# A change to a kernel

A Trainium2 kernel in raw Bass. Each change is traced through the code before it is run; then its result is given, and at the end why.

## The inputs

From the reference program:

~~~python
kernel_name = 'mk_xattn_seq_d1_seqx_r2_9a43aa'
~~~

The reference program's inputs, by name, type and shape:

~~~text
x: float32 [8, 512, 1024]
ctx_2048: float32 [8, 512, 1024]
mask_Bx1xSxS2_ff0: float32 [8, 1, 512, 512]
L0_xattn_Wq: float32 [1024, 1024]
L0_xattn_bq: float32 [1024]
L0_xattn_Wk: float32 [1024, 256]
L0_xattn_bk: float32 [256]
L0_xattn_Wv: float32 [1024, 256]
L0_xattn_bv: float32 [256]
L0_xattn_Wo: float32 [1024, 1024]
L0_xattn_bo: float32 [1024]
L0_xattn_gamma: float32 [1024]
L0_xattn_beta: float32 [1024]
~~~

## The kernel

This version passes the check below. Parts that the changes do not touch are left out, as marked.

~~~python
from contextlib import ExitStack
import concourse.bass as bass
from concourse import mybir
F32 = mybir.dt.float32
F32R = mybir.dt.float32r
ALU = mybir.AluOpType
# ... lines 7 to 28 stand in the diff
        put(-0.5, "load_stack")
# ... lines 30 to 39 stand in the diff
        for j in range(2):
            put(1.3 + j, "v_turn", j)
            put(2.2 + j, "v_out", j)
        for st in (2, 3):
            put(6.6 + 2 * (st - 2), "mask_turn", st)
            put(7.6 + 2 * (st - 2), "mask_out", st)
    if g == 7 and more:
        put(-0.7, "load_mask")
        for st in (0, 1):
            put(14.6 + 4 * st, "mask_turn", st)
# ... lines 50 to 57 stand in the diff
            x = first + gap * d
# ... lines 59 to 76 stand in the diff
    if last and g == 5:
        put(3.5, "recip", 0)
    return [e for _, _, e in sorted(at, key=lambda x: (x[0], x[1]))]
def prologue():
    at = []
    for src in range(2):
        at += [("x_load", src, 0), ("x_load", src, 1)]
        for d in range(8):
            at.append(("x_turn", src, d))
            if d + 2 < 8:
                at.append(("x_load", src, d + 2))
            at += [("x_hi", src, d), ("x_lo", src, d)]
        if src == 0:
# ... lines 90 to 99 stand in the diff
                at += [("mask_turn", m - 5), ("mask_out", m - 5)]
            if m >= 7:
                at += [("p1", i) for i in range(4 * (m - 7), min(4 * (m - 6), 16))]
            if m == 10:
                at += [("shift_neg",), ("shift_turn",), ("shift_out",)]
    return at
def attention_kernel(nc, x, ctx, mask, wq, bq, wk, bk, wv, bv, wo, bo, gamma, beta, out):
    B, L, D = x.shape
    S = ctx.shape[1]
    KV = wk.shape[1]
    HD = 32
    NG = KV // HD
    GH = D // KV
    KD = D // P
    LT, ST = L // P, S // P
    SCALE = float(HD) ** -0.5
    EPS = 1e-6
    NB = B
    assert (L, S, GH * HD, NG, KD) == (512, 512, P, 8, 8)
    STEPS = [timeline(g, True, False) for g in range(NG)]
    LAST = [timeline(g, False, True) for g in range(NG)]
    FIRST = prologue()
# ... lines 122 to 133 left out
        for g, step in enumerate(steps):
# ... lines 135 to 146 left out
    def use0(t, key):
        return FIRST0.index(key) + 1 if isinstance(t, int) and t < 0 else 20 * (t + 1) + BODY0.index(key) + 1
# ... lines 149 to 153 left out
    with ExitStack() as stack:
        def sb(name, shape, dt, where=stack):
            return where.enter_context(nc.sbuf_tensor(name, shape, dt))
        def sem(name):
            return stack.enter_context(nc.semaphore(name))
        def dram(name, shape, dt):
            return nc.dram_tensor(name, shape, dt, kind="Internal").ap()
        q_hi_d = dram("q_hi_d", [NB * NG, P, L], F32)
        q_lo_d = dram("q_lo_d", [NB * NG, P, L], F32)
        k_hi_d = dram("k_hi_d", [NB * 2, P, S], F32)
        k_lo_d = dram("k_lo_d", [NB * 2, P, S], F32)
        o_d = dram("o_d", [NB * NG, P, L], F32)
        r_d = dram("r_d", [NB * NG, GH, L], F32)
        ri_d = dram("ri_d", [NB * NG, GH, L], F32)
        w_hi = sb("w_hi", [P, KD, D + 2 * KV], F32R)
        w_lo = sb("w_lo", [P, KD, D + 2 * KV], F32R)
        xT_hi = sb("xT_hi", [P, KD, L], F32R)
        xT_lo = sb("xT_lo", [P, KD, L], F32R)
        x_raw = sb("x_raw", [P, 2, L], F32)
        ident = sb("ident", [P, P], F32)
        ones = sb("ones", [P, HD], F32)
        bq_c = sb("bq_c", [P, NG], F32)
        bq_s = sb("bq_s", [P, NG], F32)
        bkv_c = sb("bkv_c", [P, 4], F32)
        eps_c = sb("eps_c", [P, 1], F32)
# ... lines 179 to 185 stand in the diff
                return sb(name, shape, dt, first_part)
            mask_l = sb1("mask_l", [P, LT, S], F32)
            mask_s = sb1("mask_s", [P, ST, L], F32)
            probs = sb1("probs", [P, 8, L], F32)
# ... lines 190 to 200 stand in the diff
        y_sb = sb("y_sb", [P, 2, D], F32)
        z_sb = sb("z_sb", [P, 2, D], F32)
        bo_b = sb("bo_b", [P, D], F32)
        gamma_b = sb("gamma_b", [P, D], F32)
        beta_b = sb("beta_b", [P, D], F32)
        stats = sb("stats", [P, 2, 6], F32)
        mean_var = sb("mean_var", [P, 2], F32)
        std = sb("std", [P, 1], F32)
        rstd = sb("rstd", [P, 1], F32)
        bank = [stack.enter_context(nc.psum_tensor(f"bank{i}", [P, 512], F32)) for i in range(8)]
        S1, S2, O_ps, R_ps, C = bank[0:2], bank[2:4], bank[4], bank[5], bank[6:8]
        Y = bank[0:4]
        consts_ready = sem("consts_ready")
        biases_in = sem("biases_in")
        bias_scaled = sem("bias_scaled")
        w_in = [sem(f"w_in{i}") for i in range(8)]
        w_hi_done, w_lo_done = sem("w_hi_done"), sem("w_lo_done")
# ... lines 218 to 225 stand in the diff
        p1_done, max_done = sem("p1_done"), sem("max_done")
        neg_hi, neg_lo = sem("neg_hi"), sem("neg_lo")
# ... lines 228 to 234 stand in the diff
        rows_in = sem("rows_in")
        o_in = [sem(f"o_in{i}") for i in range(4)]
        normed, on_hi, on_lo = sem("normed"), sem("on_hi"), sem("on_lo")
        res_in = [sem("res_in0"), sem("res_in1")]
        res_bo = sem("res_bo")
        y_full, y_added = sem("y_full"), sem("y_added")
# ... lines 241 to 257 stand in the diff
            for g in range(NG):
                for e in STEPS[g]:
                    do(0, g, e)
            with eng.Fori(1, NB - 1) as t:
                for g in range(NG):
                    for e in STEPS[g]:
                        do(t, g, e)
            for g in range(NG):
                for e in LAST[g]:
# ... lines 267 to 272 stand in the diff
            if d >= 2:
                return use_c(t, d % 2, ("x_turn", src, d - 2))
            if src == 1:
                return use_c(t, d % 2, ("x_turn", 0, d + 6))
            if isinstance(t, int) and t < 0:
                return 0
            return use_c(t - 1, d % 2, ("x_turn", 1, d + 6))
        def mask_use(t, st):
            if st < 2:
                return use1(t - 1, ("mask_turn", st))
            return use1(t, ("mask_turn", st))
        def w_place(n):
            return (n // 2, (n % 2) * 512) if n < 16 else (n - 16, D)
        def rows_of(a, part):
            cut = NG * (NB - 1)
            r = (a[0:cut] if part == 0 else a[cut:NG * NB]).rearrange("g h l -> (g h l)")
# ... lines 289 to 295 left out
        def _(sp):
# ... lines 297 to 302 left out
            for k, n in enumerate(order):
                if k >= 8:
                    sp.wait_ge(w_lo_done, k - 7)
                for cols, src in w_piece(n):
                    sp.dma_start(probs[:, k % 8, cols], src).then_inc(w_in[k % 8], 16)
                if k == 0:
                    with nc.allow_non_contiguous_dma(reason="bias columns, once"):
                        sp.dma_start(bq_c[:, :], bq.rearrange("(g p) -> p g", p=P)).then_inc(biases_in, 16)
                        sp.dma_start(bkv_c[:, 0:2], bk.rearrange("(g p) -> p g", p=P)).then_inc(biases_in, 16)
                        sp.dma_start(bkv_c[:, 2:4], bv.rearrange("(g p) -> p g", p=P)).then_inc(biases_in, 16)
            def do(t, g, e):
                kind = e[0]
                if kind == "x_load":
                    src, d = e[1], e[2]
                    before = use_of_turn(t, src, d)
                    wait(sp, c_full[d % 2], before)
                    dram_in = (ctx, x)[src][t + 1].rearrange("(a p) d -> p a d", p=P)[:, :, d * P:(d + 1) * P]
                    sp.dma_start(x_raw[:, d % 2, :].rearrange("p (a d) -> p a d", a=LT), dram_in)\
                      .then_inc(x_in[d % 2], 16)
                elif kind == "load_mask":
# ... lines 323 to 341 stand in the diff
                    k_hi, k_lo = (a[kr][k0:k0 + HD, :] for a in (k_hi_d, k_lo_d))
                    for i, (q, k) in enumerate(((q_hi, k_hi), (q_lo, k_hi), (q_hi, k_lo))):
                        sp.dma_start(k_stack[b][HD * i:HD * (i + 1), :].bitcast(F32), k).then_inc(stack_in, 16)
                        sp.dma_start(q_stack[b][HD * i:HD * (i + 1), :, :].bitcast(F32), q).then_inc(stack_in, 16)
                elif kind == "shift_out":
                    G = group(t, g) + 1
                    b = (g + 1) % 2
                    wait(sp, c_free[1], use1(t, ("shift_turn", g)))
# ... lines 350 to 357 stand in the diff
                        sp.wait_ge(wo_lo_done, n - 1)
# ... lines 359 to 375 stand in the diff
            sp.dma_start(beta_b[:, :], beta.rearrange("(a d) -> a d", a=1).broadcast_to([P, D])).then_inc(rows_in, 16)
            def load_o(b, g):
                n = NG * b + g
                wait(sp, on_lo, n - 3)
                sp.dma_start(o_raw[:, g % 4, :], o_d[n]).then_inc(o_in[g % 4], 16)
                for h in range(GH):
                    sp.dma_start(r_inv[HD * h:HD * (h + 1), g % 4, :],
                                 ri_d[n][h:h + 1, :].broadcast_to([HD, L])).then_inc(o_in[g % 4], 16)
            def load_res(b, lt):
                T = LT * b + lt
                wait(sp, y_added, 2 * (T - 1))
                sp.dma_start(x_res[:, lt % 2, :], x[b, lt * P:(lt + 1) * P, :]).then_inc(res_in[lt % 2], 16)
            def store(b, lt):
                T = LT * b + lt
                sp.wait_ge(z_done, T + 1)
                sp.dma_start(out[b, lt * P:(lt + 1) * P, :], z_sb[:, lt % 2, :]).then_inc(z_stored[lt % 2], 16)
            sp.wait_ge(ri_stored, 16)
            for g in range(NG):
                load_o(0, g)
                if g == 3:
                    load_res(0, 0)
                    load_res(0, 1)
# ... lines 398 to 417 stand in the diff
        def _(pool):
            nc.gpsimd.memset(ident[:, :], 0.0).then_inc(consts_ready, 1)
            nc.gpsimd.memset(ones[:, :], 1.0).then_inc(consts_ready, 1)
            nc.gpsimd.memset(eps_c[:, :], EPS).then_inc(consts_ready, 1)
            for i in range(2):
                pool.wait_ge(consts_ready, 3 + i)
                nc.gpsimd.memset(k_stack[i][96:98, :].bitcast(F32), 1.0).then_inc(consts_ready, 1)
# ... lines 425 to 435 stand in the diff
                d_hi, _ = halves(odd)
                pool.wait_ge(on_hi, n + 1)
                nc.gpsimd.tensor_tensor(d_lo[:, g, :], o_raw[:, g % 4, :], d_hi[:, g, :].bitcast(F32),
                                        ALU.subtract).then_inc(on_lo, 1)
            def residual(b, lt):
                T = LT * b + lt
                pool.wait_ge(res_in[lt % 2], 16 * (2 * b + lt // 2 + 1))
                nc.gpsimd.tensor_tensor(x_res[:, lt % 2, :], x_res[:, lt % 2, :], bo_b[:, :], ALU.add)\
                  .then_inc(res_bo, 1)
# ... lines 445 to 447 left out
            def batch_rows(b, odd, more):
                for lt in range(LT):
                    residual(b, lt)
                    if more:
                        lo(b + 1, 2 * lt, 1 - odd)
                        lo(b + 1, 2 * lt + 1, 1 - odd)
            with pool.Fori(0, NB // 2 - 1) as p:
                batch_rows(2 * p, 0, True)
                batch_rows(2 * p + 1, 1, True)
            batch_rows(NB - 2, 0, True)
            batch_rows(NB - 1, 1, False)
        @block.scalar
        def _(act):
            order = list(range(16, 24)) + list(range(16))
            count = [0] * 8
            for k, n in enumerate(order):
                count[k % 8] += 32 if n >= 16 else 16
                act.wait_ge(w_in[k % 8], count[k % 8])
                d, c = w_place(n)
                nc.scalar.activation(w_hi[:, d, c:c + 512], probs[:, k % 8, :], ACT.Copy).then_inc(w_hi_done, 1)
            act.wait_ge(biases_in, 48)
            nc.scalar.mul(bq_s[:, :], bq_c[:, :], SCALE).then_inc(bias_scaled, 1)
            act.wait_ge(bias_scaled, 1)
            def do(t, g, e):
                kind = e[0]
# ... lines 473 to 497 stand in the diff
                    wait(act, pv_done, 4 * NG * t)
                    nc.scalar.activation(v_sb[:, :, j * P:(j + 1) * P],
                                         C[1][:, :].rearrange("p (s d) -> p s d", s=ST), ACT.Copy)\
                      .then_inc(c_free[1], 1)
                elif kind == "mask_out":
                    st = e[1]
                    act.wait_ge(c_full[1], use1(t, ("mask_turn", st)))
                    nt = t + 1 if g == 7 else t
                    wait(act, masked, 128 * nt - 16 + 4 * st + 4 if not (isinstance(nt, int) and nt == 0) else 0)
                    nc.scalar.activation(mask_s[:, st, :], C[1][:, :], ACT.Copy).then_inc(c_free[1], 1)
                elif kind == "shift_out":
                    G = group(t, g) + 1
                    act.wait_ge(c_full[1], use1(t, ("shift_turn", g)))
                    wait(act, shift_in, 32 * G)
                    nc.scalar.activation(shift_rows[:, :], C[1][0:32, 0:P], ACT.Copy).then_inc(c_free[1], 1)
                elif kind == "p2":
                    i = e[1]
# ... lines 515 to 536 stand in the diff
                act.wait_ge(normed, n + 1)
                wait(act, y_full, 8 * (b - 1) if not (isinstance(b, int) and b == 0) else 0)
                nc.scalar.activation(d_hi[:, g, :], o_raw[:, g % 4, :], ACT.Copy).then_inc(on_hi, 1)
            def root(b, lt):
                T = LT * b + lt
                act.wait_ge(y_mv, T + 1)
                nc.scalar.activation(std[:, :], mean_var[:, 1:2], ACT.Sqrt, bias=eps_c[:, :]).then_inc(y_std, 1)
            for g in range(NG):
                hi(0, g, 0)
            def batch_rows(b, odd, more):
                for lt in range(LT):
                    if more:
                        hi(b + 1, 2 * lt, 1 - odd)
                        hi(b + 1, 2 * lt + 1, 1 - odd)
                    root(b, lt)
            batch_rows(0, 0, True)
            batch_rows(1, 1, True)
            with act.Fori(1, NB // 2 - 1) as p:
                batch_rows(2 * p, 0, True)
                batch_rows(2 * p + 1, 1, True)
            batch_rows(NB - 2, 0, True)
            batch_rows(NB - 1, 1, False)
        @block.vector
        def _(dve):
            order = list(range(16, 24)) + list(range(16))
            for k, n in enumerate(order):
                dve.wait_ge(w_hi_done, k + 1)
                d, c = w_place(n)
                nc.vector.tensor_tensor(w_lo[:, d, c:c + 512], probs[:, k % 8, :],
                                        w_hi[:, d, c:c + 512].bitcast(F32), ALU.subtract).then_inc(w_lo_done, 1)
            def do(t, g, e):
# ... lines 568 to 589 stand in the diff
                                                   scale=1.0, scalar=LOWEST, op0=ALU.add, op1=ALU.max,
                                                   accum_out=row_max[:, i:i + 1]).then_inc(max_done, 1)
                elif kind == "shift_neg":
                    G = group(t, g) + 1
                    dve.wait_ge(max_done, 16 * (G + 1))
                    if not (isinstance(t, int) and t < 0):
                        pt, pg = (t, g - 1) if g > 0 else (t - 1, NG - 1)
                        dve.wait_ge(c_full[1], use1(pt, ("shift_turn", pg)))
                    nc.vector.tensor_scalar(shift[:, 0:16], row_max[:, :], -1.0, None, ALU.mult).then_inc(neg_hi, 1)
                    dve.wait_ge(neg_hi, G + 1)
                    nc.vector.scalar_tensor_tensor(out=shift[:, 16:32], in0=row_max[:, :], scalar=-1.0,
                                                   in1=shift[:, 0:16].bitcast(F32), op0=ALU.mult, op1=ALU.subtract)\
                      .then_inc(neg_lo, 1)
                elif kind == "p2":
                    i = e[1]
                    st = i // 4
                    n = 16 * group(t, g) + i
                    if g == 0 and i % 4 == 0:
                        dve.wait_ge(c_free[1], mask_use(t, st))
                    dve.wait_ge(p2_done, n + 1)
                    nc.vector.tensor_tensor(S2[i % 2][:, :], S2[i % 2][:, :], mask_s[:, st, :], ALU.add)\
                      .then_inc(masked, 1)
                elif kind == "recip":
                    dve.wait_ge(r_in, 16)
                    nc.vector.reciprocal(sums[:, 0:EARLY], sums[:, 0:EARLY]).then_inc(r_done, 1)
            walk(dve, do)
            dve.wait_ge(r_in, 32)
            nc.vector.reciprocal(sums[:, EARLY:], sums[:, EARLY:]).then_inc(r_done, 1)
# ... lines 618 to 624 left out
            def rows(b, lt):
# ... lines 626 to 628 left out
                for c in range(2):
                    dve.wait_ge(y_full, 2 * T + c + 1)
                    nc.vector.tensor_tensor(y_sb[:, i, c * 512:(c + 1) * 512], Y[2 * i + c][:, :],
                                            x_res[:, i, c * 512:(c + 1) * 512], ALU.add).then_inc(y_added, 1)
# ... lines 633 to 635 left out
                dve.wait_ge(wo_hi_done, 16)
# ... lines 637 to 639 left out
                wait(dve, z_stored[i], 16 * (2 * b + lt // 2))
                nc.vector.scalar_tensor_tensor(out=z_sb[:, i, :], in0=y_sb[:, i, :], scalar=mean_var[:, 0:1],
                                               in1=gamma_b[:, :], op0=ALU.subtract, op1=ALU.mult).then_inc(y_cen, 1)
# ... lines 643 to 646 left out
                nc.vector.scalar_tensor_tensor(out=z_sb[:, i, :], in0=z_sb[:, i, :], scalar=rstd[:, :],
                                               in1=beta_b[:, :], op0=ALU.mult, op1=ALU.add).then_inc(z_done, 1)
            def batch_rows(b, more):
                for lt in range(LT):
                    if more:
                        norm(b + 1, 2 * lt)
                        norm(b + 1, 2 * lt + 1)
                    rows(b, lt)
# ... lines 655 to 659 left out
        def _(pe):
            pe.wait_ge(consts_ready, 6)
            def do(t, g, e):
                kind = e[0]
                if kind == "x_turn":
                    src, d = e[1], e[2]
                    c = d % 2
                    n = use_c(t, c, ("x_turn", src, d))
                    pe.wait_ge(x_in[c], 16 * (8 * (t + 1) + 4 * src + d // 2 + 1))
                    wait(pe, c_free[c], n - 1)
                    for a in range(LT):
                        mm = nc.tensor.transpose(C[c][:, a * P:(a + 1) * P], x_raw[:, c, a * P:(a + 1) * P],
                                                 ident[:, :])
                    mm.then_inc(c_full[c], 1)
                elif kind == "mm":
                    m, a, b = e[1], e[2], e[3]
                    col = D + m * P if m < 4 else (m - 4) * P
                    if a == 0:
# ... lines 678 to 681 left out
                        wait(pe, c_free[0], use0(t, ("mm", m)) - 1)
                        if m in (0, 4):
                            for c in range(2):
                                pe.wait_ge(c_free[c], use_c(t, c, ("x_turn", m // 4, 6 + c)))
                    for n in range(a, b):
                        d, part = n // 3, n % 3
                        w = (w_lo, w_hi, w_hi)[part]
                        xx = (xT_hi, xT_lo, xT_hi)[part]
                        mm = nc.tensor.matmul(C[0][:, :], w[:, d, col:col + P], xx[:, d, :],
                                              start=(n == 0), stop=(n == 23))
                    if b == 24:
                        mm.then_inc(c_full[0], 1)
                elif kind == "v_turn":
                    j = e[1]
                    n = use1(t, e)
                    wait(pe, c_free[1], n - 1)
                    if j == 0:
                        pe.wait_ge(c_free[0], use0(t - 1, ("mm", 3)))
                    for s in range(ST):
                        mm = nc.tensor.transpose(C[1][:, s * P:(s + 1) * P], vT_sb[:, j, s * P:(s + 1) * P],
                                                 ident[:, :])
                    mm.then_inc(c_full[1], 1)
                elif kind == "mask_turn":
                    st = e[1]
                    n = use1(t, e)
                    wait(pe, c_free[1], n - 1)
                    if st == 0:
                        pe.wait_ge(mask_in, 16 * (t + 2))
                    for a in range(LT):
                        mm = nc.tensor.transpose(C[1][:, a * P:(a + 1) * P], mask_l[:, a, st * P:(st + 1) * P],
                                                 ident[:, :])
                    mm.then_inc(c_full[1], 1)
                elif kind == "shift_turn":
                    G = group(t, g) + 1
                    wait(pe, c_free[1], use1(t, ("shift_turn", g)) - 1)
                    pe.wait_ge(neg_lo, G + 1)
                    nc.tensor.transpose(C[1][0:32, 0:P], shift[:, :].bitcast(F32), ident[:, :])\
                      .then_inc(c_full[1], 1)
                elif kind == "p1":
                    i = e[1]
                    G = group(t, g) + 1
                    b = (g + 1) % 2
                    h, lt = i // 4, i % 4
                    if i == 0:
                        pe.wait_ge(stack_in, 96 * (G + 1))
                    wait(pe, max_done, 16 * G + i - 1)
                    nc.tensor.matmul(S1[i % 2][:, :], q_stack[b][0:96, h, lt * P:(lt + 1) * P], k_stack[b][0:96, :],
                                     start=True, stop=True).then_inc(p1_done, 1)
                elif kind == "p2":
                    i = e[1]
                    G = group(t, g)
                    b = g % 2
                    st, h = i // 4, i % 4
                    if i == 0:
                        pe.wait_ge(shift_in, 32 * (G + 1))
                    wait(pe, exp_done, 16 * G + i - 1)
                    nc.tensor.matmul(S2[i % 2][:, :], k_stack[b][0:98, st * P:(st + 1) * P], q_stack[b][0:98, h, :],
# ... lines 739 to 761 stand in the diff
                pe.wait_ge(on_lo, NG * (b + 1))
                for lt in range(LT):
                    T = LT * b + lt
                    i = lt % 2
                    for c in range(2):
                        if isinstance(b, int) and b == 0 and lt < 2:
                            pe.wait_ge(exp_done, 16 * NG * NB)
                            pe.wait_ge(max_done, 16 * NG * NB)
                        else:
                            pe.wait_ge(y_added, 2 * (T - 2) + c + 1)
                        for k in range(KD):
                            for n, (o, w) in enumerate(((d_hi, w_lo), (d_lo, w_hi), (d_hi, w_hi))):
                                mm = nc.tensor.matmul(Y[2 * i + c][:, :], o[:, k, lt * P:(lt + 1) * P],
                                                      w[:, k, c * 512:(c + 1) * 512],
                                                      start=(k == 0 and n == 0), stop=(k == KD - 1 and n == 2))
                        mm.then_inc(y_full, 1)
# ... lines 778 to 784 left out
def kernel(**inputs):
# ... lines 786 to 791 left out
    for name in _INS:
        a = _np.ascontiguousarray(inputs[name])
        arrays[f"in_{name}_dram"] = a
        args.append(nc.dram_tensor(f"in_{name}_dram", a.shape, _mybir.dt.from_np(a.dtype), kind="ExternalInput").ap())
    shape = inputs["x"].shape
    args.append(nc.dram_tensor("out_0_dram", shape, _mybir.dt.float32, kind="ExternalOutput").ap())
# ... lines 798 to 800 left out
~~~

## The check

Each version is built for the chip and then run in the instruction-level simulator with its race detector on. The run must end, and the outputs must be finite and agree with the reference within bounds. A version can fail by a data race, a semaphore race, a deadlock, NaN or inf, wrong values, a read of memory that it has not written, or a refusal by the build. The simulator fills memory that was never written with NaN and refuses most reads of bytes that still belong to an earlier tile.

## Change 1, to the kernel above

~~~diff
--- before.py
+++ after.py
@@ -7,22 +7,18 @@
 ACT = mybir.ActivationFunctionType
 P = 128
 LOWEST = -3.4028234e38
+HEAD, TAIL = 5, 7
+FILL = 8
 def timeline(g, project, last):
     at = []
     def put(pos, *entry):
         at.append((pos, len(at), entry))
     more = not (last and g == 7)
-    p2_at, p1_at = [], []
-    pos = 0
-    for _ in range(6):
-        p2_at.append(pos)
-        pos += 1
-    for n in range(21):
-        (p2_at if n % 4 == 3 else p1_at).append(pos)
-        pos += 1
-    for _ in range(5):
-        p2_at.append(pos)
-        pos += 1
+    mixed = 32 - HEAD - TAIL
+    inner = 16 - HEAD - TAIL
+    p2_at = list(range(HEAD)) + [HEAD + (mixed * (n + 1)) // (inner + 1) - 1 for n in range(inner)] + \
+        list(range(32 - TAIL, 32))
+    p1_at = [pos for pos in range(32) if pos not in p2_at]
     for i, x in enumerate(p2_at):
         put(x, "p2", i)
     if more:
@@ -30,10 +26,12 @@
         for i, x in enumerate(p1_at):
             put(x, "p1", i)
         put(p1_at[-1] + 0.4, "shift_neg")
-        put(29.5, "shift_turn")
-        put(30.5, "shift_out")
+        put(p2_at[-TAIL] + 0.6, "shift_turn")
+        put(p2_at[-TAIL + 1] + 0.6, "shift_out")
     put(p2_at[1] + 0.1, "pv_before")
-    put(p2_at[3] + 0.1, "out_group")
+    put(p2_at[2] + 0.1, "out_before")
+    put(p2_at[3] + 0.1, "sums_before")
+    put(p2_at[7] + 0.1, "sums_out_before")
     for st in range(3):
         put(p2_at[4 * st + 5] + 0.1, "pv", st)
     if g == 0:
@@ -50,8 +48,8 @@
             put(16.6 + 4 * st, "mask_out", st)
     if project and g in (0, 3):
         src = g // 3
-        first = 11.0 if g == 0 else 1.0
-        gap = (31.0 - first - 3) / 8
+        first = 11.0 if g == 0 else 3.0
+        gap = (31.0 - first - 1) / 8
         for d in range(2):
             put(-0.4, "x_load", src, d)
         for d in range(8):
@@ -59,18 +57,25 @@
             put(x, "x_turn", src, d)
             if d + 2 < 8:
                 put(x + 0.01, "x_load", src, d + 2)
-            put(x + 1.2, "x_hi", src, d)
-            put(x + 1.9, "x_lo", src, d)
+            put(x + 1.0, "x_hi", src, d)
+            put(x + 1.5, "x_lo", src, d)
     if project and g in (1, 2, 4, 5, 6, 7):
-        j0 = 2 * (g - 1) if g < 3 else 4 + 2 * (g - 4)
-        for a in range(2):
-            m = j0 + a
-            for n in range(12):
-                put(16 * a + n + 0.5, "mm", m, 2 * n, 2 * n + 2)
-            kind = "v_keep" if m in (2, 3) else "split"
-            put(16 * a + 12.7, kind, m)
-            if kind == "split":
-                put(16 * a + 14.2, "split_lo", m)
+        m = 2 * (g - 1) if g < 3 else 4 + 2 * (g - 4)
+        where = []
+        for pos in range(2, 32):
+            alone = pos < HEAD or pos >= 32 - TAIL
+            where += [pos + 0.5] * (2 if alone else 1)
+        where += [31.8] * FILL
+        where = sorted(where + where[HEAD:48])[:48] if len(where) < 48 else where[:24] + where[-24:]
+        for n in range(0, 48, 2):
+            put(where[n], "mm", m + n // 24, n % 24, n % 24 + 2)
+        put(where[23] + 0.7, "keep", m, 0)
+        put(where[23] + 1.4, "split", m, 0)
+    if g in (2, 3, 5, 6, 7, 0) and (project or g == 0):
+        m = {2: 1, 3: 3, 5: 5, 6: 7, 7: 9, 0: 11}[g]
+        back = 1 if g == 0 else 0
+        put(0.6, "keep", m, back)
+        put(1.2, "split", m, back)
     if last and g in (1, 2, 3, 4):
         for n in range(4):
             put(4.5 + 7 * n, "wo_hi_lo", 4 * (g - 1) + n)
@@ -90,10 +95,7 @@
             at.append(("load_mask",))
         for m in (range(4) if src == 0 else range(4, 12)):
             at.append(("mm", m, 0, 24))
-            if m in (2, 3):
-                at.append(("v_keep", m))
-            else:
-                at += [("split", m), ("split_lo", m)]
+            at += [("keep", m, 0), ("split", m, 0)]
             if m == 4:
                 at.append(("load_stack",))
             if m in (5, 6):
@@ -179,7 +181,9 @@
         row_max = sb("row_max", [P, 4 * GH], F32)
         shift = sb("shift", [P, 2 * 4 * GH], F32R)
         shift_rows = sb("shift_rows", [2 * 4 * GH, P], F32R)
-        sums = sb("sums", [P, NG * NB * GH * L // P], F32)
+        vT_sb = sb("vT_sb", [P, 2, S], F32)
+        sums = vT_sb[:, :, :].rearrange("p a s -> p (a s)")
+        assert NG * NB * GH * L // P == 2 * S
         EARLY = NG * (NB - 1) * GH * L // P
         with ExitStack() as first_part:
             def sb1(name, shape, dt):
@@ -190,11 +194,10 @@
             q_stack = [sb1(f"q_stack{i}", [98, GH, L], F32R) for i in range(2)]
             k_stack = [sb1(f"k_stack{i}", [98, S], F32R) for i in range(2)]
             v_sb = sb1("v_sb", [P, ST, KV], F32)
-            vT_sb = sb1("vT_sb", [P, 2, S], F32)
+            part = sb1("part", [P, L], F32)
             part_hi = sb1("part_hi", [P, L], F32R)
-            part_lo = sb1("part_lo", [P, L], F32R)
-            o_sb = sb1("o_sb", [P, L], F32)
-            r_sb = sb1("r_sb", [P, L], F32)
+            acc = sb1("acc", [P, GH, L], F32)
+            out_sb = sb1("out_sb", [P, L], F32)
         o_raw = sb("o_raw", [P, 4, L], F32)
         r_inv = sb("r_inv", [P, 4, L], F32)
         x_res = sb("x_res", [P, 2, D], F32)
@@ -218,8 +221,8 @@
         x_in = [sem("x_in0"), sem("x_in1")]
         c_full = [sem("c_full0"), sem("c_full1")]
         c_free = [sem("c_free0"), sem("c_free1")]
-        hi_done = sem("hi_done")
-        biased = sem("biased")
+        x_hi_done = sem("x_hi_done")
+        part_hi_done, part_lo_done = sem("part_hi_done"), sem("part_lo_done")
         qk_stored = sem("qk_stored")
         mask_in = sem("mask_in")
         stack_in = sem("stack_in")
@@ -228,7 +231,8 @@
         shift_in = sem("shift_in")
         p2_done, masked, exp_done = sem("p2_done"), sem("masked"), sem("exp_done")
         pv_done = sem("pv_done")
-        o_out, o_stored = sem("o_out"), sem("o_stored")
+        acc_done, sum_done = sem("acc_done"), sem("sum_done")
+        o_out, r_out, out_stored = sem("o_out"), sem("r_out"), sem("out_stored")
         wo_in = [sem("wo_in0"), sem("wo_in1")]
         wo_hi_done, wo_lo_done = sem("wo_hi_done"), sem("wo_lo_done")
         r_in, r_done, ri_stored = sem("r_in"), sem("r_done"), sem("ri_stored")
@@ -241,17 +245,18 @@
         y_stat, y_mv, y_std, y_rstd, y_cen = (sem(n) for n in ("y_stat", "y_mv", "y_std", "y_rstd", "y_cen"))
         z_done = sem("z_done")
         z_stored = [sem("z_stored0"), sem("z_stored1")]
-        HI_PER_BATCH = 16 + 2 + 8
-        HI_ORDER = [e for e in FIRST if e[0] in ("x_hi", "split")]
-        assert HI_ORDER == [e for step in STEPS for e in step if e[0] in ("x_hi", "split")]
-        SPLITS = [e[1] for e in HI_ORDER if e[0] == "split"]
-        def hi_no(t, e):
-            return HI_PER_BATCH * (t + 1) + HI_ORDER.index(e) + 1
+        SPLITS = [0, 1, 4, 5, 6, 7, 8, 9, 10, 11]
+        def x_hi_no(t, src, d):
+            return 2 * KD * (t + 1) + KD * src + d + 1
         def split_no(t, m):
             return 10 * (t + 1) + SPLITS.index(m) + 1
         def wait(eng, s, value):
             if not (isinstance(value, int) and value <= 0):
                 eng.wait_ge(s, value)
+        def counted_ahead(eng, *values):
+            for v in values:
+                if not isinstance(v, int):
+                    eng.lower_val(v)
         def walk(eng, do):
             for e in FIRST:
                 do(-1, NG - 1, e)
@@ -267,6 +272,10 @@
                     do(NB - 1, g, e)
         def group(t, g):
             return NG * t + g
+        def first(t, g):
+            return isinstance(t, int) and t == 0 and g == 0
+        def made_before(t, e):
+            return isinstance(t, int) and t == 0 and e[2] == 1
         def use_c(t, c, key):
             return use0(t, key) if c == 0 else use1(t, key)
         def use_of_turn(t, src, d):
@@ -323,19 +332,21 @@
                     wait(sp, max_done, 128 * (t + 1))
                     sp.dma_start(mask_l[:, :, :], mask[t + 1, 0].rearrange("(a p) s -> p a s", p=P))\
                       .then_inc(mask_in, 16)
-                elif kind == "split_lo":
-                    m = e[1]
-                    wait(sp, c_free[0], use0(t, ("mm", m)))
+                elif kind == "split" and e[1] not in (2, 3) and not made_before(t, e):
+                    m, nt = e[1], t - e[2]
+                    sp.wait_ge(part_lo_done, split_no(nt, m))
                     hi_dst, lo_dst = (k_hi_d, k_lo_d) if m < 2 else (q_hi_d, q_lo_d)
-                    row = 2 * (t + 1) + m if m < 2 else NG * (t + 1) + m - 4
+                    row = 2 * (nt + 1) + m if m < 2 else NG * (nt + 1) + m - 4
                     sp.dma_start(hi_dst[row], part_hi[:, :].bitcast(F32)).then_inc(qk_stored, 16)
-                    sp.dma_start(lo_dst[row], part_lo[:, :].bitcast(F32)).then_inc(qk_stored, 16)
+                    sp.dma_start(lo_dst[row], part[:, :]).then_inc(qk_stored, 16)
                 elif kind == "load_stack":
                     G = group(t, g) + 1
                     b = (g + 1) % 2
-                    wait(sp, p2_done, 16 * (G - 1))
                     nt, ng = (t, g + 1) if g + 1 < NG else (t + 1, 0)
-                    wait(sp, qk_stored, 32 * split_no(nt - 1, 4 + ng))
+                    counts = 16 * (G - 1), 32 * split_no(nt - 1, 4 + ng)
+                    counted_ahead(sp, *counts)
+                    wait(sp, p2_done, counts[0])
+                    wait(sp, qk_stored, counts[1])
                     q_hi, q_lo = (a[G].rearrange("(h d) l -> d h l", h=GH) for a in (q_hi_d, q_lo_d))
                     kr = 2 * nt + ng // 4
                     k0 = HD * (ng % 4)
@@ -350,8 +361,10 @@
                     for r in range(2):
                         sp.dma_start(q_stack[b][96 + r:97 + r, :, :].bitcast(F32),
                                      shift_rows[16 * r:16 * (r + 1), :].bitcast(F32)).then_inc(shift_in, 16)
-                elif kind == "out_group" and not (isinstance(t, int) and t == 0 and g == 0):
-                    store_group(group(t, g) - 1)
+                elif kind == "out_before" and not first(t, g):
+                    store_o(group(t, g) - 1)
+                elif kind == "sums_out_before" and not first(t, g):
+                    store_r(group(t, g) - 1)
                 elif kind == "wo_hi_lo":
                     n = e[1]
                     if n >= 2:
@@ -359,17 +372,20 @@
                     sp.dma_start(x_raw[:, n % 2, :], wo[(n // 2) * P:(n // 2 + 1) * P,
                                                         (n % 2) * 512:(n % 2 + 1) * 512]).then_inc(wo_in[n % 2], 16)
                 elif kind == "recip":
-                    sp.wait_ge(o_stored, 32 * NG * (NB - 1))
+                    sp.wait_ge(out_stored, 32 * NG * (NB - 1))
                     sp.dma_start(sums[:, 0:EARLY], rows_of(r_d, 0)).then_inc(r_in, 16)
                     sp.wait_ge(r_done, 1)
                     sp.dma_start(rows_of(ri_d, 0), sums[:, 0:EARLY]).then_inc(ri_stored, 16)
-            def store_group(G):
-                sp.wait_ge(o_out, 2 * (G + 1))
-                sp.dma_start(o_d[G], o_sb[:, :]).then_inc(o_stored, 16)
-                sp.dma_start(r_d[G], r_sb[0:P:HD, :]).then_inc(o_stored, 16)
+            def store_o(G):
+                sp.wait_ge(o_out, G + 1)
+                sp.dma_start(o_d[G], out_sb[:, :]).then_inc(out_stored, 16)
+            def store_r(G):
+                sp.wait_ge(r_out, G + 1)
+                sp.dma_start(r_d[G], out_sb[0:P:HD, :]).then_inc(out_stored, 16)
             walk(sp, do)
-            store_group(NB * NG - 1)
-            sp.wait_ge(o_stored, 32 * NG * NB)
+            store_o(NB * NG - 1)
+            store_r(NB * NG - 1)
+            sp.wait_ge(out_stored, 32 * NG * NB)
             sp.dma_start(sums[:, EARLY:], rows_of(r_d, 1)).then_inc(r_in, 16)
             sp.dma_start(bo_b[:, :], bo.rearrange("(a d) -> a d", a=1).broadcast_to([P, D])).then_inc(rows_in, 16)
             sp.dma_start(gamma_b[:, :], gamma.rearrange("(a d) -> a d", a=1).broadcast_to([P, D])).then_inc(rows_in, 16)
@@ -398,20 +414,26 @@
             sp.wait_ge(r_done, 2)
             sp.dma_start(rows_of(ri_d, 1), sums[:, EARLY:]).then_inc(ri_stored, 16)
             sp.wait_ge(ri_stored, 32)
-            def batch_rows(b, more):
+            load_o(1, 0)
+            load_o(1, 1)
+            def batch_rows(b, more, further):
                 for lt in range(LT):
-                    if more:
-                        load_o(b + 1, 2 * lt)
-                        load_o(b + 1, 2 * lt + 1)
+                    if lt < 3 and more:
+                        load_o(b + 1, 2 * lt + 2)
+                        load_o(b + 1, 2 * lt + 3)
+                    if lt == 3 and further:
+                        load_o(b + 2, 0)
+                        load_o(b + 2, 1)
                     store(b, lt)
-                    if lt + 2 < LT:
+                    if lt >= 2 and more:
+                        load_res(b + 1, lt - 2)
+                    elif lt < 2:
                         load_res(b, lt + 2)
-                    elif more:
-                        load_res(b + 1, lt - 2)
-            batch_rows(0, True)
-            with sp.Fori(1, NB - 1) as b:
-                batch_rows(b, True)
-            batch_rows(NB - 1, False)
+            batch_rows(0, True, True)
+            with sp.Fori(1, NB - 2) as b:
+                batch_rows(b, True, True)
+            batch_rows(NB - 2, True, False)
+            batch_rows(NB - 1, False, False)
             sp.wait_ge(z_stored[0], 16 * 2 * NB)
             sp.wait_ge(z_stored[1], 16 * 2 * NB)
         @block.gpsimd
@@ -425,11 +447,30 @@
             pool.wait_ge(consts_ready, 5)
             nc.gpsimd.affine_select(out=ident[:, :], in_=ident[:, :], compare_op=ALU.not_equal, fill=1.0, base=0,
                                     pattern=[[-1, P]], channel_multiplier=1).then_inc(consts_ready, 1)
-            for n in range(16):
-                pool.wait_ge(wo_hi_done, n + 1)
-                k, c = n // 2, (n % 2) * 512
-                nc.gpsimd.tensor_tensor(w_lo[:, k, c:c + 512], x_raw[:, n % 2, :],
-                                        w_hi[:, k, c:c + 512].bitcast(F32), ALU.subtract).then_inc(wo_lo_done, 1)
+            def do(t, g, e):
+                kind = e[0]
+                if kind == "split" and e[1] not in (2, 3) and not made_before(t, e):
+                    pool.wait_ge(part_hi_done, split_no(t - e[2], e[1]))
+                    nc.gpsimd.tensor_tensor(part[:, :], part[:, :], part_hi[:, :].bitcast(F32), ALU.subtract)\
+                      .then_inc(part_lo_done, 1)
+                elif kind == "p2" and e[1] >= 4:
+                    i = e[1]
+                    G = group(t, g)
+                    st, h = i // 4, i % 4
+                    if st == 1 and h == 0:
+                        wait(pool, sum_done, G)
+                    if st >= 2:
+                        pool.wait_ge(acc_done, 12 * G + 4 * (st - 2) + h + 1)
+                    pool.wait_ge(exp_done, 16 * G + i + 1)
+                    nc.gpsimd.tensor_tensor(acc[:, h, :], probs[:, h, :] if st == 1 else acc[:, h, :],
+                                            probs[:, 4 * (st % 2) + h, :], ALU.add).then_inc(acc_done, 1)
+                elif kind == "wo_hi_lo":
+                    n = e[1]
+                    pool.wait_ge(wo_hi_done, n + 1)
+                    k, c = n // 2, (n % 2) * 512
+                    nc.gpsimd.tensor_tensor(w_lo[:, k, c:c + 512], x_raw[:, n % 2, :],
+                                            w_hi[:, k, c:c + 512].bitcast(F32), ALU.subtract).then_inc(wo_lo_done, 1)
+            walk(pool, do)
             def lo(b, g, odd):
                 n = NG * b + g
                 _, d_lo = halves(odd)
@@ -473,25 +514,21 @@
                 if kind == "x_hi":
                     src, d = e[1], e[2]
                     act.wait_ge(c_full[d % 2], use_c(t, d % 2, ("x_turn", src, d)))
-                    nc.scalar.activation(xT_hi[:, d, :], C[d % 2][:, :], ACT.Copy).then_inc(hi_done, 1)
-                elif kind == "split":
-                    m = e[1]
-                    act.wait_ge(c_full[0], use0(t, ("mm", m)))
-                    n = split_no(t, m)
-                    if m < 2:
-                        nc.scalar.activation(C[0][:, :], C[0][:, :], ACT.Identity, bias=bkv_c[:, m:m + 1])\
-                          .then_inc(biased, 1)
+                    nc.scalar.activation(xT_hi[:, d, :], C[d % 2][:, :], ACT.Copy).then_inc(x_hi_done, 1)
+                elif kind == "keep" and not made_before(t, e):
+                    m, nt = e[1], t - e[2]
+                    act.wait_ge(c_full[0], use0(nt, ("mm", m)))
+                    if m in (2, 3):
+                        nc.scalar.activation(vT_sb[:, m - 2, :], C[0][:, :], ACT.Identity, bias=bkv_c[:, m:m + 1])\
+                          .then_inc(c_free[0], 1)
                     else:
-                        nc.scalar.activation(C[0][:, :], C[0][:, :], ACT.Identity, scale=SCALE,
-                                             bias=bq_s[:, m - 4:m - 3]).then_inc(biased, 1)
-                    act.wait_ge(biased, n)
-                    wait(act, qk_stored, 32 * (n - 1))
-                    nc.scalar.activation(part_hi[:, :], C[0][:, :], ACT.Copy).then_inc(hi_done, 1)
-                elif kind == "v_keep":
-                    m = e[1]
-                    act.wait_ge(c_full[0], use0(t, ("mm", m)))
-                    nc.scalar.activation(vT_sb[:, m - 2, :], C[0][:, :], ACT.Identity, bias=bkv_c[:, m:m + 1])\
-                      .then_inc(c_free[0], 1)
+                        wait(act, qk_stored, 32 * (split_no(nt, m) - 1))
+                        scale, bias = (1.0, bkv_c[:, m:m + 1]) if m < 2 else (SCALE, bq_s[:, m - 4:m - 3])
+                        nc.scalar.activation(part[:, :], C[0][:, :], ACT.Identity, scale=scale, bias=bias)\
+                          .then_inc(c_free[0], 1)
+                elif kind == "split" and e[1] not in (2, 3) and not made_before(t, e):
+                    act.wait_ge(c_free[0], use0(t - e[2], ("mm", e[1])))
+                    nc.scalar.activation(part_hi[:, :], part[:, :], ACT.Copy).then_inc(part_hi_done, 1)
                 elif kind == "v_out":
                     j = e[1]
                     act.wait_ge(c_full[1], use1(t, ("v_turn", j)))
@@ -515,22 +552,30 @@
                     n = 16 * group(t, g) + i
                     act.wait_ge(masked, n + 1)
                     wait(act, pv_done, 4 * group(t, g) + i // 4 - 1)
+                    st, h = i // 4, i % 4
+                    wait(act, acc_done, 12 * group(t, g) + (h - 7, h - 3, h + 1, h + 1)[st])
                     nc.scalar.activation(probs[:, i % 8, :], S2[i % 2][:, :], ACT.Exp).then_inc(exp_done, 1)
-                elif kind == "out_group" and not (isinstance(t, int) and t == 0 and g == 0):
-                    out_group(group(t, g) - 1)
+                elif kind == "out_before" and not first(t, g):
+                    out_o(group(t, g) - 1)
+                elif kind == "sums_out_before" and not first(t, g):
+                    out_r(group(t, g) - 1)
                 elif kind == "wo_hi_lo":
                     n = e[1]
                     act.wait_ge(wo_in[n % 2], 16 * (n // 2 + 1))
                     k, c = n // 2, (n % 2) * 512
                     act.wait_ge(c_full[0], 20 * NB)
                     nc.scalar.activation(w_hi[:, k, c:c + 512], x_raw[:, n % 2, :], ACT.Copy).then_inc(wo_hi_done, 1)
-            def out_group(G):
+            def out_o(G):
                 act.wait_ge(pv_done, 4 * (G + 1))
-                wait(act, o_stored, 32 * G)
-                nc.scalar.activation(o_sb[:, :], O_ps[:, :], ACT.Copy).then_inc(o_out, 1)
-                nc.scalar.activation(r_sb[:, :], R_ps[:, :], ACT.Copy).then_inc(o_out, 1)
+                wait(act, out_stored, 32 * G)
+                nc.scalar.activation(out_sb[:, :], O_ps[:, :], ACT.Copy).then_inc(o_out, 1)
+            def out_r(G):
+                act.wait_ge(sum_done, G + 1)
+                act.wait_ge(out_stored, 32 * G + 16)
+                nc.scalar.activation(out_sb[:, :], R_ps[:, :], ACT.Copy).then_inc(r_out, 1)
             walk(act, do)
-            out_group(NB * NG - 1)
+            out_o(NB * NG - 1)
+            out_r(NB * NG - 1)
             def hi(b, g, odd):
                 n = NG * b + g
                 d_hi, _ = halves(odd)
@@ -568,22 +613,16 @@
                 kind = e[0]
                 if kind == "x_lo":
                     src, d = e[1], e[2]
-                    dve.wait_ge(hi_done, hi_no(t, ("x_hi", src, d)))
+                    dve.wait_ge(x_hi_done, x_hi_no(t, src, d))
                     nc.vector.tensor_tensor(xT_lo[:, d, :], C[d % 2][:, :], xT_hi[:, d, :].bitcast(F32),
                                             ALU.subtract).then_inc(c_free[d % 2], 1)
-                elif kind == "split_lo":
-                    m = e[1]
-                    dve.wait_ge(hi_done, hi_no(t, ("split", m)))
-                    nc.vector.tensor_tensor(part_lo[:, :], C[0][:, :], part_hi[:, :].bitcast(F32),
-                                            ALU.subtract).then_inc(c_free[0], 1)
                 elif kind == "p1":
                     i = e[1]
                     n = 16 * (group(t, g) + 1) + i
                     h, lt = i // 4, i % 4
                     if i == 0:
                         dve.wait_ge(mask_in, 16 * (t + 2) if g == 7 else 16 * (t + 1))
-                    if not isinstance(n, int):
-                        dve.lower_val(n + 1)
+                    counted_ahead(dve, n + 1)
                     dve.wait_ge(w_hi_done, 24)
                     dve.wait_ge(p1_done, n + 1)
                     nc.vector.tensor_tensor_reduce(out=S1[i % 2][:, :], in0=S1[i % 2][:, :], in1=mask_l[:, lt, :],
@@ -739,23 +778,30 @@
                                      start=True, stop=True).then_inc(p2_done, 1)
                 elif kind == "pv":
                     pv(t, group(t, g), g, e[1])
-                elif kind == "pv_before" and not (isinstance(t, int) and t == 0 and g == 0):
+                elif kind == "sums_before" and not first(t, g):
+                    sums_over_keys(group(t, g) - 1)
+                elif kind == "pv_before" and not first(t, g):
                     pv(t, group(t, g) - 1, (g - 1) % NG, 3)
             def pv(t, G, g, st):
                 pe.wait_ge(exp_done, 16 * G + 4 * st + 4)
                 if st == 0:
-                    wait(pe, o_out, 2 * G)
+                    wait(pe, o_out, G)
                     if g == 0:
                         pe.wait_ge(c_free[1], use1(t, ("v_turn", 1)))
                 for h in range(GH):
                     mm = nc.tensor.matmul(O_ps[HD * h:HD * (h + 1), :], v_sb[:, st, HD * g:HD * (g + 1)],
                                           probs[:, 4 * (st % 2) + h, :], start=(st == 0), stop=(st == ST - 1))
+                mm.then_inc(pv_done, 1)
+            def sums_over_keys(G):
+                pe.wait_ge(acc_done, 12 * (G + 1))
+                wait(pe, r_out, G)
                 for h in range(GH):
-                    mm = nc.tensor.matmul(R_ps[HD * h:HD * (h + 1), :], ones[:, :], probs[:, 4 * (st % 2) + h, :],
-                                          start=(st == 0), stop=(st == ST - 1))
-                mm.then_inc(pv_done, 1)
+                    mm = nc.tensor.matmul(R_ps[HD * h:HD * (h + 1), :], ones[:, :], acc[:, h, :],
+                                          start=True, stop=True)
+                mm.then_inc(sum_done, 1)
             walk(pe, do)
             pv(NB - 1, NB * NG - 1, NG - 1, 3)
+            sums_over_keys(NB * NG - 1)
             pe.wait_ge(wo_lo_done, 16)
             def batch_rows(b, odd):
                 d_hi, d_lo = halves(odd)
~~~

### Trace

1. Hunks in order.
- `timeline`: p2/p1 positions, the shift events, `out_before`, `sums_before`, `sums_out_before`, x spacing, two mm blocks per step, `keep`/`split` events with a `back` index.
- `prologue`: `keep`, `split` with back 0.
- SBUF: `sums` becomes a view of `vT_sb`; new `part`, `acc`, `out_sb`; gone `part_lo`, `o_sb`, `r_sb`.
- Semaphores: `x_hi_done`, `part_hi_done`, `part_lo_done`, `acc_done`, `sum_done`, `r_out`, `out_stored`.
- sp: split stores, `counted_ahead`, `store_o`/`store_r`, output-phase loads moved ahead.
- pool: a walk with the low-part subtract, the acc adds, and wo low parts.
- act: `keep`, `split`, exp waits, `out_o`/`out_r`. dve: `x_lo` wait. pe: row sums from `acc` into `R_ps`.

2. Positions. mixed=20, inner=4, so p2_at = 0-4, 8, 12, 16, 20, 25-31 (16 entries); p1_at = 5,6,7,9,10,11,13,14,15,17,18,19,21,22,23,24 (16). shift_neg 24.4, turn 25.6, out 26.6. pv at 8.1, 25.1, 29.1. `where` has 6+20+14+8=48 entries, already sorted; the first m ends at where[22]=21.5, keep 23.2, split 23.9, the next m starts at 23.5. All 24 slices of each m appear, b==24 once each.

3. SBUF bytes per partition. Outer: w 98304, xT 32768, x_raw 4096, ident 512, ones 128, biases and eps 84, row_max 64, shift 128, shift_rows 512, vT_sb 4096 = 140692. First part: masks 16384, probs 16384, q_stack 16384, k_stack 4096, v_sb 4096, part 2048, part_hi 2048, acc 8192, out_sb 2048 = 71680. Sum 212372 against about 212,800. It fits by about 400 bytes, and small rounding of the tiny tensors stays inside. The assertion 128·NB = 1024 needs NB=8; any allocator padding beyond that is not printed.

4. Does the `recip` DMA into `vT_sb` hit live V data? Its last writer is keep m=3 at t=6; its last reader is `v_turn` at t=7,g=0 (2.3). sp waits `out_stored` ≥ 32·56. The last of these needs `r_out` 56, issued by act at 16.1 of t=7,g=0, after `v_out` 1 waited on `c_full[1]` from that `v_turn`. LAST makes only keep 11, which goes to `part`. Ordered.

5. `part` chain. keep waits `qk_stored` 32(n-1), writes `part`, increments `c_free[0]`. split waits that count, writes `part_hi`. Pool waits `part_hi_done` n, subtracts in place, increments `part_lo_done`; sp waits n and stores both. n: m=0→1, m=4→3, m=11→10. The next keep needs both stores, so neither buffer is overwritten early and `qk_stored` never mixes two values of n. The low part stays F32 in DRAM and enters the stack through the same bitcast DMA; at worst its last bits round.

6. Second-half keeps: map 2→1, 3→3, 5→5, 6→7, 7→9, 0→11 with back 1. At t=0 `made_before` skips 11, which the prologue produced; at t=1 nt=0; at t=7 nt=6, row 8·7+7=63. PE starts the next m at 2.5 after keep at 0.6; at 23.5 after keep at 23.2. load_stack for ng=7 is at g=6, long after store 11 at 1.2 of g=0. No missing producer.

7. Does the new x schedule overwrite xT while mm 3 or mm 11 reads it? `x_turn` d=0 waits for the previous `c_free[0]`, the keep of that m, which waited for its last matmul. x_hi follows `c_full[0]`. For g=3 the order is 0.6, 3.0, 4.0; for g=0, 0.6, 11, 12. `x_hi_no` is 16(t+1)+8src+d+1, matching one act increment per x_hi. Step g=0: C[1] turn 5 at 22.9 is freed at 24.4, shift 25.6/26.6, turn 7 at 27.6; g=3: 19.9 freed 21.4, shift, then 26.625 after 26.6. The count tables for `use1` are left out; they cannot be judged.

8. acc adds: 12 per group. st=1 adds slots h and 4+h (i=4+h), count 12G+h+1; st=2 gives 12G+4+h+1; st=3 12G+8+h+1. Pool waits acc_done 12G+4(st-2)+h+1, exactly the earlier add on that h, so the in-place read is covered. act before overwriting: st=0 needs add st=2 of G-1: 12(G-1)+5+h = 12G+h-7, matches. st=1 needs 12G+h-3, matches. st=2 and 3 need 12G+h+1, the st=1 add which read both slots. The pv_done wait covers PE readers. At G=0 the negative counts are skipped.

9. Row sums: PE at 3.1 of group G waits acc_done 12G (adds of G-1, last at 31) and r_out G-1. Pool's first write of `acc` waits sum_done G at position 4. out_r at 16.1 waits sum_done and out_stored 32(G-1)+16. Each `R_ps` quadrant is written by one start=True matmul, which clears its bank × quadrant bits as the Trainium skill's PSUM page describes. `acc` is fully written by st=1 before any read. Pool touches only SBUF, as that engine must.

10. Deadlock. Every wait names a producer earlier in position, or the same event in a chain: exp st=2 at 20 needs the add at 4 and pv 0 at 8.1; exp st=3 at 28 needs pv 1 at 25.1; pv_before 1.1 needs the previous exps; pv 0 at 8.1 needs o_out from 2.1. Pool's split at 23.9 waits for act's at 23.9, which waits on the keep at 23.2. Final calls pv, sums, out_o, out_r, store_o, store_r agree.

11. `out_sb`: out_o waits 32G, store_o adds 16, out_r waits 32G+16, store_r adds 16. Only one DMA is in flight, so no shared-semaphore ambiguity as the skill's DMA page warns.

12. wo: act waits c_full[0] 160; pool subtracts after wo_hi_done n+1, sp reloads after wo_lo_done n-1. Events at 4.5+7n in the same order on three engines.

13. Output phase. load_o(1,0), n=8, waits on_lo 5, met by batch 0's lows. At b, lt=1: n=8(b+1)+4 waits on_lo 8(b+1)+1, produced at pool step lt=0. At lt=3: n=8(b+2) waits 8(b+1)+5, pool step 2, whose res loads went out at sp step 0. Last pairs: b=6 loads batch 7's 2..7, its 0,1 came from b=5. Each n loads once and in order. The second-part tensors reuse addresses only after out_stored 2048, which includes every acc read.

14. Forecast: no printed line fails. The riskiest access is the `sums` DMA over `vT_sb`, closed by `sp.wait_ge(out_stored, 32 * NG * (NB - 1))` behind act's `v_out`. What remains is the margin of about 400 bytes, register use in longer loops, and the unseen count tables.

Verdict before the run: it passes the check (chance of passing: 77 in 100).

### Result

The version passed the check.

## Why change 1 passed

A near version deadlocked:

~~~text
DeadlockException: Deadlock detected!
simulate(): machine quiescent with 45 timeline(s) still parked — deadlock:
  core 0 I-12651: parked on SemWait { wait: SyncWait { sync_type: semaphore, id: 132, ant_name: Some("exp_done"), wait_mode: sem_ge_imm, wait_value: Some(921), wait_reg: None }, receive_overhead_ns: 29 }
  core 0 I-2586: parked on SemWait { wait: SyncWait { sync_type: semaphore, id: 132, ant_name: Some("exp_done"), wait_mode: sem_ge_imm, wait_value: Some(921), wait_reg: None }, receive_overhead_ns: 35 }
[cut]
~~~

From that version to this one:

~~~diff
--- before.py
+++ after.py
@@ -465,10 +465,11 @@
                     nc.gpsimd.tensor_tensor(acc[:, h, :], probs[:, h, :] if st == 1 else acc[:, h, :],
                                             probs[:, 4 * (st % 2) + h, :], ALU.add).then_inc(acc_done, 1)
+                elif kind == "wo_hi_lo":
+                    n = e[1]
+                    pool.wait_ge(wo_hi_done, n + 1)
+                    k, c = n // 2, (n % 2) * 512
+                    nc.gpsimd.tensor_tensor(w_lo[:, k, c:c + 512], x_raw[:, n % 2, :],
+                                            w_hi[:, k, c:c + 512].bitcast(F32), ALU.subtract).then_inc(wo_lo_done, 1)
             walk(pool, do)
-            for n in range(16):
-                pool.wait_ge(wo_hi_done, n + 1)
-                k, c = n // 2, (n % 2) * 512
-                nc.gpsimd.tensor_tensor(w_lo[:, k, c:c + 512], x_raw[:, n % 2, :],
-                                        w_hi[:, k, c:c + 512].bitcast(F32), ALU.subtract).then_inc(wo_lo_done, 1)
             def lo(b, g, odd):
                 n = NG * b + g
~~~

The riskiest place is the order of Pool's work in the last batch. Change 1 gives Pool a walk whose row-sum adds wait on `exp_done`. The `wo` low parts must run inside that walk, and `elif kind == "wo_hi_lo":` in Pool's `do` puts them there.

In the near version they came after `walk(pool, do)`. Its message shows two waits for `exp_done` 921. Pool's `pool.wait_ge(exp_done, 16 * G + i + 1)` gives 16·57 + 8 + 1 = 921 for G=57 (t=7, g=1) and i=8. PE's `wait(pe, exp_done, 16 * G + i - 1)` gives the same number for G=57 and i=10. Both lack the exp of i=8 in that group.

The message prints neither engine nor partner, so the rest of the cycle is likely, read from the code:
- ACT runs that exp at position 20. Before it, at 18.5, comes piece n=2, which waits for `wo_in[0]` to reach 32.
- sp loads piece 2 only after `sp.wait_ge(wo_lo_done, n - 1)`, a count of 1.
- Pool would give that count only after its walk.

In this version Pool meets piece 0 at 4.5, before the add at 20, so the count arrives. The kernel before the change had no Pool walk: the loop over 16 pieces waited only on `wo_hi_done`.

The rule comes from the code: each engine runs its list in order, so a count another engine needs mid-walk must be produced before or during the walk, ahead of the producer's waits that depend on it.

On a chip. No chip run of this version is shown, and a pass in the simulator leaves that open.

The trace in hindsight. The forecast was right. Steps 10 and 12 decided it. Step 12 notes "Events at 4.5+7n in the same order on three engines", which is the protecting fact, but never joins it to step 10's exp chain: ACT's piece 2 at 18.5 stands before exp i=8 at 20. Step 14 names the `sums` transfer over `vT_sb` as riskiest; its guard holds, but the near version broke elsewhere. The recount gives 212372 bytes, about 400 under the limit of about 212,800. The pass settles, for build and simulator, the doubts about that margin, the registers and the left-out `use1` tables that steps 3, 7 and 14 leave open.

To carry over. When an engine gains an in-order walk with waits on other engines, check that every count those engines need from it during the walk is produced before or inside the walk, at a position before the waits that depend on it.
